# A change to a kernel

A Trainium2 kernel in Tile for eight cores. Each change is traced through the code before it is run; then its result is given, and at the end why.

## The reference

~~~python
import numpy as np
import jax
import jax.numpy as jnp
def _softmax(x, axis=-1):
    return jax.nn.softmax(x, axis=axis)
def _gelu(x):
    return jax.nn.gelu(x, approximate=True)
def _silu(x):
    return jax.nn.silu(x)
def _sigmoid(x):
    return jax.nn.sigmoid(x)
def _layernorm(x, axis=-1, eps=1e-5):
    m = jnp.mean(x, axis=axis, keepdims=True)
    v = jnp.var(x, axis=axis, keepdims=True)
    return (x - m) / jnp.sqrt(v + eps)
def _scatter_add(tgt, idx, src, axis=0):
    return tgt.at[idx].add(src)
def _segment_sum(src, seg, n):
    return jax.ops.segment_sum(src, seg, n)
kernel_name = 'mk_conv_preact_d1_conv_nchw256_8b64b0'
def setup_float32(seed: int = 0):
    np.random.seed(seed)
    _w = jnp.asarray
    def _rec_inputs():
        import jax
        import jax.numpy as jnp
        _gk = jax.random.key(0)
        x = 7.22e-05 + 1 * jax.random.normal(jax.random.fold_in(_gk, 1), (32, 256, 32, 32), jnp.float32)
        return x
    x = _rec_inputs()
    def _L0_conv_setup():
        import jax, jax.numpy as jnp
        import numpy as np
        N_HEADS = 8
        EMBED_C = 256
        OUT_C = 256
        MASK_CENTER = True
        def _to_multihead(t):
            B, C, S = t.shape
            return jnp.transpose(t.reshape(B, N_HEADS, C // N_HEADS, S), (0, 1, 3, 2))
        key = jax.random.key(0)
        ks = jax.random.split(key, 5)
        B, C, H, W = (32, 256, 32, 32)
        x = jax.random.normal(ks[0], (B, C, H, W), dtype=jnp.float32)
        s = 1.0 / np.sqrt(C)
        q_w = jax.random.normal(ks[1], (EMBED_C, C), dtype=jnp.float32) * s
        q_b = jax.random.normal(ks[2], (EMBED_C,), dtype=jnp.float32) * s
        kv_w = jax.random.normal(ks[3], (EMBED_C + OUT_C, C), dtype=jnp.float32) * s
        kv_b = jax.random.normal(ks[4], (EMBED_C + OUT_C,), dtype=jnp.float32) * s
        return {'x': x, 'q_w': q_w, 'q_b': q_b, 'kv_w': kv_w, 'kv_b': kv_b}
    _L0_conv_all = _L0_conv_setup()
    _L0_conv_in = {k: v for k, v in _L0_conv_all.items() if k in ('q_w', 'q_b', 'kv_w', 'kv_b', )}
    del _L0_conv_all
    return {
        "x": x,
        "L0_conv_q_w": _L0_conv_in["q_w"],
        "L0_conv_q_b": _L0_conv_in["q_b"],
        "L0_conv_kv_w": _L0_conv_in["kv_w"],
        "L0_conv_kv_b": _L0_conv_in["kv_b"],
    }
def reference_float32(x, L0_conv_q_w, L0_conv_q_b, L0_conv_kv_w, L0_conv_kv_b):
    import jax
    import jax.numpy as jnp
    def _L0_conv_ref(x, q_w, q_b, kv_w, kv_b):
        import jax, jax.numpy as jnp
        import numpy as np
        N_HEADS = 8
        EMBED_C = 256
        OUT_C = 256
        MASK_CENTER = True
        def _to_multihead(t):
            B, C, S = t.shape
            return jnp.transpose(t.reshape(B, N_HEADS, C // N_HEADS, S), (0, 1, 3, 2))
        B, C, H, W = x.shape
        S = H * W
        xf = x.reshape(B, C, S)
        q = jnp.einsum('oc,bcs->bos', q_w, xf) + q_b[None, :, None]
        kv = jnp.einsum('oc,bcs->bos', kv_w, xf) + kv_b[None, :, None]
        k, v = (kv[:, :EMBED_C], kv[:, EMBED_C:])
        q = _to_multihead(q)
        k = _to_multihead(k)
        v = _to_multihead(v)
        dk = k.shape[-1]
        mask = jnp.tril(jnp.ones((S, S), dtype=x.dtype), -int(MASK_CENTER))
        scores = jnp.einsum('bhqd,bhkd->bhqk', q, k) / jnp.sqrt(jnp.asarray(dk, x.dtype))
        scores = jnp.where(mask == 0, jnp.asarray(-10000.0, x.dtype), scores)
        attn = jax.nn.softmax(scores, axis=-1)
        attn = jnp.where(mask == 0, jnp.asarray(0.0, x.dtype), attn)
        out = jnp.einsum('bhqk,bhkd->bhqd', attn, v)
        out = jnp.transpose(out, (0, 1, 3, 2)).reshape(B, OUT_C, H, W)
        return out
    def _gn(v, G=32, eps=1e-5):
        B_, C_, H_, W_ = v.shape
        g = v.reshape(B_, G, C_ // G, H_, W_)
        m = jnp.mean(g, axis=(2, 3, 4), keepdims=True)
        s = jnp.var(g, axis=(2, 3, 4), keepdims=True)
        return ((g - m) / jnp.sqrt(s + eps)).reshape(v.shape)
    def _ln_c(v, eps=1e-6):
        m = jnp.mean(v, axis=1, keepdims=True)
        s = jnp.var(v, axis=1, keepdims=True)
        return (v - m) / jnp.sqrt(s + eps)
    def _ln_t(v, eps=1e-5):
        m = jnp.mean(v, axis=-1, keepdims=True)
        s = jnp.var(v, axis=-1, keepdims=True)
        return (v - m) / jnp.sqrt(s + eps)
    def _to_tokens(v):
        B_, C_, H_, W_ = v.shape
        return v.reshape(B_, C_, H_ * W_).transpose(0, 2, 1)
    def _from_tokens(t, like):
        B_, C_, H_, W_ = like.shape
        return t.transpose(0, 2, 1).reshape(B_, C_, H_, W_)
    x = x + _L0_conv_ref(_gn(x), L0_conv_q_w, L0_conv_q_b, L0_conv_kv_w, L0_conv_kv_b)
    return x
def setup_inputs():
    return {k: jnp.asarray(v).astype(jnp.bfloat16) for k, v in setup_float32(0).items()}
def reference(**inputs):
    out = reference_float32(**{k: v.astype(jnp.float32) for k, v in inputs.items()})
    return jax.tree.map(lambda v: v.astype(jnp.bfloat16), out)
~~~

## The kernel

This version passes the check below.

~~~python
import concourse.bass as bass
import concourse.tile as tile
from concourse import mybir
BF = mybir.dt.bfloat16
F32 = mybir.dt.float32
ALU = mybir.AluOpType
ACTF = mybir.ActivationFunctionType
def input_shard_spec():
    return {"x": (("core_a", "core_b", "hbm"), None, None, None)}
def kernel(tc, ins, outs):
    nc = tc.nc
    x = ins["x"]
    out = outs[0]
    NI = x.shape[0]
    S = 1024
    CH = 256
    NC = S // CH
    xv = x[:, :, :, :].rearrange("b (t p) h w -> b p t (h w)", p=128)
    ov = out[:, :, :, :].rearrange("(r b) (t p) h w -> b t p r (h w)", b=NI, p=128)
    scale = 1.0 / float(32.0) ** 0.5
    from contextlib import ExitStack
    with ExitStack() as es:
        cpool = es.enter_context(tc.sbuf_pool(name="const", bufs=1))
        rpool = es.enter_context(tc.sbuf_pool(name="recv", bufs=1))
        xpool = es.enter_context(tc.sbuf_pool(name="x", bufs=1))
        qkv = es.enter_context(tc.sbuf_pool(name="qkv", bufs=2))
        ppool = es.enter_context(tc.sbuf_pool(name="p", bufs=7))
        wk = es.enter_context(tc.sbuf_pool(name="wk", bufs=2))
        sps = es.enter_context(tc.psum_pool(name="sps", bufs=3))
        ops = es.enter_context(tc.psum_pool(name="ops", bufs=2))
        recv = [[rpool.tile([128, 8, S], BF, name=f"rv{b}_{t}") for t in range(2)] for b in range(NI)]
        cc = es.enter_context(
            tc.collective(
                replica_groups=[list(range(8))],
                shared_outs=[recv[b][t][:] for b in range(NI) for t in range(2)],
                sems=2 * NI - 1 + NC,
            )
        )
        xt = []
        for b in range(NI):
            xt.append(xpool.tile([128, 2, S], BF, name=f"x{b}"))
        nc.sync.dma_start(out=xt[0][:, 0, :], in_=xv[0][:, 0, :])
        nc.scalar.dma_start(out=xt[0][:, 1, :], in_=xv[0][:, 1, :])
        wq = ppool.tile([128, 2, 256], BF, name="wq", tag="pt")
        nc.sync.dma_start(out=wq[:], in_=ins["L0_conv_q_w"][:, :].rearrange("(t p) c -> p t c", p=128))
        wkv = ppool.tile([128, 4, 256], BF, name="wkv", tag="pt")
        nc.sync.dma_start(out=wkv[:], in_=ins["L0_conv_kv_w"][:, :].rearrange("(t p) c -> p t c", p=128))
        bqk = cpool.tile([128, 4], BF, name="bqk")
        nc.sync.dma_start(out=bqk[:, 0:2], in_=ins["L0_conv_q_b"][:].rearrange("(t p) -> p t", p=128))
        nc.sync.dma_start(out=bqk[:, 2:4], in_=ins["L0_conv_kv_b"][0:256].rearrange("(t p) -> p t", p=128))
        bv1 = cpool.tile([1, 256], BF, name="bv1")
        nc.sync.dma_start(out=bv1[:], in_=ins["L0_conv_kv_b"][256:512].rearrange("(o c) -> o c", o=1))
        for b in range(1, NI):
            nc.sync.dma_start(out=xt[b][:], in_=xv[b])
        E = mybir.EngineType
        es.enter_context(tc.manual_schedule(engines={E.PE, E.DVE, E.Activation, E.Pool}))
        ones = cpool.tile([128, 128], BF, name="ones")
        nc.vector.memset(ones[:], 1.0)
        wact = cpool.tile([128, 1], F32, name="wact")
        nc.scalar.activation(wact[:], ones[:, 0:1], ACTF.Exp)
        ident = cpool.tile([128, 128], BF, name="ident")
        nc.gpsimd.affine_select(out=ident[:], in_=ones[:, :128], pattern=[[-1, 128]], compare_op=ALU.is_equal,
                                fill=0.0, base=0, channel_multiplier=1)
        gmat = cpool.tile([128, 128], F32, name="gmat")
        nc.vector.memset(gmat[:], 0.125)
        nc.gpsimd.affine_select(out=gmat[:], in_=gmat[:], pattern=[[-8, 16], [0, 8]], compare_op=ALU.is_ge,
                                fill=0.0, base=0, channel_multiplier=1)
        nc.gpsimd.affine_select(out=gmat[:], in_=gmat[:], pattern=[[8, 16], [0, 8]], compare_op=ALU.is_ge,
                                fill=0.0, base=7, channel_multiplier=-1)
        neghalf = cpool.tile([128, 2], F32, name="neghalf")
        nc.vector.memset(neghalf[:], -0.5)
        wT = cpool.tile([128, 2, 768], BF, name="wT")
        for ct in range(2):
            tp = sps.tile([128, 768], BF, name="tp", tag="S")
            for o in range(6):
                src = wq[:, o, ct * 128 : ct * 128 + 128] if o < 2 else wkv[:, o - 2, ct * 128 : ct * 128 + 128]
                nc.tensor.transpose(tp[:, o * 128 : o * 128 + 128], src, ident[:])
            nc.scalar.copy(wT[:, ct, :], tp[:])
        bvb = cpool.tile([128, 256], BF, name="bvb")
        bp = sps.tile([128, 256], F32, name="bp", tag="S")
        nc.tensor.matmul(bp[:], lhsT=ones[0:1, 0:128], rhs=bv1[:], start=True, stop=True)
        nc.scalar.copy(bvb[:], bp[:])
        dones = cpool.tile([128, 32], BF, name="dones")
        dsel = cpool.tile([128, NC, 32], BF, name="dsel")
        rsel = cpool.tile([128, NC, 4, 32], BF, name="rsel")
        dinit = cpool.tile([128, CH], F32, name="dinit")
        nu = cpool.tile([128, 2], F32, name="nu")
        def late_consts():
            nc.vector.memset(dones[:], 1.0)
            nc.vector.memset(dinit[:], 1.0)
            rs = rsel[:].rearrange("p c h f -> p f c h")[:, 0]
            nc.vector.tensor_reduce(nu[:, 0:1], rs[:, 1:], op=ALU.add, axis=mybir.AxisListType.XY)
            nc.vector.tensor_reduce(nu[:, 1:2], rs, op=ALU.add, axis=mybir.AxisListType.XY)
            nc.vector.tensor_scalar(nu[:], nu[:], -1.0, 1.0, ALU.mult, ALU.add)
            nc.vector.tensor_scalar(dinit[:, 1:], dinit[:, 1:], nu[:, 1:2], None, ALU.mult)
            nc.vector.tensor_copy(dinit[:, 0:1], nu[:, 0:1])
        st_img = {}
        def norm_parts(b, xcuts=((0, 512), (512, 1024))):
            D = {"done": set()}
            st_img[b] = D
            def alloc():
                D["stats"] = wk.tile([128, 2, 2, 6], F32, name="stats")
                D["mv"] = wk.tile([128, 2, 2], F32, name="mv")
                D["q"] = [qkv.tile([128, S], BF, name=f"q{t}") for t in range(2)]
                D["k"] = [qkv.tile([128, S], BF, name=f"k{t}") for t in range(2)]
                D["v"] = qkv.tile([128, 8, 256], BF, name="v")
            def st(t, k):
                def f():
                    if t == 0 and k == 0:
                        alloc()
                    nc.vector.bn_stats(D["stats"][:, t, k, :], xt[b][:, t, k * 512 : k * 512 + 512])
                    if k == 1:
                        nc.vector.bn_aggr(D["mv"][:, t, :], D["stats"][:, t, :, :])
                return f
            def chain_a():
                mv = D["mv"]
                sq = wk.tile([128, 2], F32, name="sq")
                nc.vector.tensor_tensor(sq[:], mv[:, :, 0], mv[:, :, 0], ALU.mult)
                nc.vector.scalar_tensor_tensor(mv[:, :, 1], mv[:, :, 1], 1e-5, sq[:], ALU.add, ALU.add)
            def chain_b():
                mv = D["mv"]
                gp = aux()
                nc.tensor.matmul(gp[:, 0:4], lhsT=gmat[:], rhs=mv[:].rearrange("p a b -> p (a b)"), start=True, stop=True)
                gs = wk.tile([128, 2, 2], F32, name="gs")
                D["gs"] = gs
                nc.vector.tensor_copy(gs[:].rearrange("p a b -> p (a b)"), gp[:, 0:4])
                sq2 = wk.tile([128, 2], F32, name="sq2")
                nc.vector.tensor_tensor(sq2[:], gs[:, :, 0], gs[:, :, 0], ALU.mult)
                var = wk.tile([128, 2], F32, name="var")
                nc.vector.tensor_tensor(var[:], gs[:, :, 1], sq2[:], ALU.subtract)
                nc.vector.tensor_scalar(var[:], var[:], 1e-5, None, ALU.max)
                rstd = wk.tile([128, 2], F32, name="rstd")
                D["rstd"] = rstd
                nc.gpsimd.tensor_tensor(rstd[:], var[:], neghalf[:], ALU.pow)
            def xn(lo, hi):
                def f():
                    if lo == 0:
                        D["nmr"] = wk.tile([128, 2], F32, name="nmr")
                        nc.vector.scalar_tensor_tensor(D["nmr"][:], D["gs"][:, :, 0], -1.0, D["rstd"][:], ALU.mult, ALU.mult)
                        D["xn"] = qkv.tile([128, 2, S], BF, name="xn", bufs=1)
                    sl = slice(lo, hi)
                    for t in range(2):
                        nc.vector.tensor_scalar(D["xn"][:, t, sl], xt[b][:, t, sl], D["rstd"][:, t : t + 1],
                                                D["nmr"][:, t : t + 1], ALU.mult, ALU.add)
                return f
            return [st(0, 0), st(0, 1), st(1, 0), st(1, 1), chain_a, chain_b] + [xn(lo, hi) for lo, hi in xcuts]
        def aux():
            return ops.tile([128, 512], F32, name="aux", tag="od")
        def qk(b, which, t, lo, w=512, eng="v"):
            def f():
                D = st_img[b]
                D["done"].update(("qk"[which], t, i) for i in range(lo // 256, (lo + w) // 256))
                dst = D["q" if which == 0 else "k"][t]
                pp = aux()
                o = which * 256 + t * 128
                sl = slice(lo, lo + w)
                for ct in range(2):
                    nc.tensor.matmul(pp[:, :w], lhsT=wT[:, ct, o : o + 128], rhs=D["xn"][:, ct, sl],
                                     start=(ct == 0), stop=(ct == 1))
                bias = bqk[:, which * 2 + t : which * 2 + t + 1]
                if eng == "v":
                    nc.vector.tensor_scalar(dst[:, sl], pp[:, :w], bias, None, ALU.add)
                else:
                    nc.scalar.activation(dst[:, sl], pp[:, :w], ACTF.Identity, bias=bias)
            return f
        def vv(b, m):
            def f():
                D = st_img[b]
                D["done"].add(("v", m))
                pp = aux()
                for n in range(2):
                    kb = 2 * m + n
                    for ct in range(2):
                        nc.tensor.matmul(pp[:, n * 256 : n * 256 + 256], lhsT=D["xn"][:, ct, kb * 128 : kb * 128 + 128],
                                         rhs=wT[:, ct, 512:768], start=(ct == 0), stop=(ct == 1))
                nc.vector.tensor_tensor(D["v"][:, 2 * m : 2 * m + 2, :], pp[:].rearrange("p (a b) -> p a b", a=2),
                                        bvb[:].unsqueeze(1).broadcast_to([128, 2, 256]), ALU.add)
            return f
        zero = cpool.tile([128, 128], BF, name="zero")
        nc.vector.memset(zero[:], 0.0)
        def keep_warm():
            if cur.get("open"):
                od = cur["od"]
                nc.tensor.matmul(od[:, 0, :], lhsT=zero[:], rhs=wT[:, 0, 0:CH], start=False, stop=False,
                                 skip_group_check=True)
        def ensure(D, keys):
            while not all(k in D["done"] for k in keys):
                _, f, w = pq.pop(0)
                f()
                load[0] += w
        def emit_S(b, t, c, j):
            D = st_img[b]
            ensure(D, [("k", t, j), ("q", t, c)])
            Q, K = D["q"][t], D["k"][t]
            diag = j == c
            w = 384 if diag else 512
            pts = []
            for g in range(2):
                sp = sps.tile([128, 2, 512], F32, name="sp", tag="S")
                for i in range(2):
                    for u in range(2):
                        h = 2 * g + u
                        kb = 2 * j + i
                        r = slice(32 * h, 32 * h + 32)
                        lo, off = (256, 128) if diag and i == 1 else (i * 256, 0)
                        nc.tensor.matmul(sp[:, u, lo : lo + CH - off], lhsT=K[r, kb * 128 : kb * 128 + 128],
                                         rhs=Q[r, c * CH + off : c * CH + CH], start=True, stop=True)
                pt = ppool.tile([128, 2, 512], BF, name="pt")
                nc.scalar.activation(pt[:, :, :w], sp[:, :, :w], ACTF.Exp, scale=scale)
                if diag:
                    v = pt[:].rearrange("p u (i f) -> p u i f", i=2)[:, :, :, :128]
                    nc.gpsimd.affine_select(out=v, in_=v, pattern=[[0, 2], [0, 2], [1, 128]], compare_op=ALU.is_ge,
                                            fill=0.0, base=-1, channel_multiplier=-1)
                pts.append(pt)
            return pts
        cur = {}
        vq, pq, oq, fq, rq = [], [], [], [], []
        def emit_PV(slot, pts, now):
            b, t, c, j, first, last, direct = slot
            D = st_img[b]
            ensure(D, [("v", j)])
            V = D["v"]
            if first:
                cur["od"] = ops.tile([128, 2, CH], F32, name="od", tag="od")
            od = cur["od"]
            diag = j == c
            for kind in range(2):
                for i in range(2):
                    for h in range(4):
                        r = slice(32 * h, 32 * h + 32)
                        if kind == 0:
                            lhsT = V[:, 2 * j + i, 128 * t + 32 * h : 128 * t + 32 * h + 32]
                        else:
                            lhsT = dones[:] if direct else dsel[:, c, :]
                        lo, off = (256, 128) if diag and i == 1 else (i * 256, 0)
                        nc.tensor.matmul(od[r, kind, off:], lhsT=lhsT, rhs=pts[h // 2][:, h % 2, lo : lo + CH - off],
                                         start=(first and kind == 0 and i == 0), stop=(last and kind == 1 and i == 1),
                                         skip_group_check=True, tile_position=(0, 32 * h))
            cur["open"] = not last
            if not last:
                return
            if direct:
                cs = slice(c * CH, c * CH + CH)
                final = t == 1 and c == NC - 1
                G = {"od": od}
                if not final:
                    G["od"] = wk.tile([128, 2, CH], F32, name="odc", bufs=1)
                    nc.vector.tensor_copy(G["od"][:], od[:])
                def inv(n, w):
                    def f():
                        o = G["od"]
                        if n == 0:
                            G["rd"] = wk.tile([128, CH], F32, name="rd", tag="rec")
                            G["ot"] = wk.tile([128, CH], BF, name="otd", tag="dsb")
                            if c == 0:
                                nc.vector.tensor_scalar(o[:, 1, 0:1], o[:, 1, 0:1], 1.0, None, ALU.add)
                        nc.vector.reciprocal(G["rd"][:, n : n + w], o[:, 1, n : n + w])
                    return f
                def fin():
                    at = wk.tile([128, CH], BF, name="atd", tag="recb")
                    nc.vector.tensor_tensor(at[:], G["od"][:, 0, :], G["rd"][:], ALU.mult)
                    nc.vector.tensor_tensor(G["ot"][:], at[:], xt[b][:, t, cs], ALU.add)
                    sem = cc.sems[2 * b + t + c]
                    dst = recv[b][t][:, :, cs]
                    inc = cc.remote_dma_broadcast_einops(dst, G["ot"][:], remote_sem=sem, repeat="R p f -> S p R f")
                    cc.wait_inc(sem, inc, acquire=[dst])
                    nc.sync.dma_start(out=ov[b, t][:, :, cs], in_=dst)
                lag = 0 if final else 1
                fq.extend([(now, inv(0, 128), 1.0), (now + lag, inv(128, 128), 1.0), (now + lag, fin, 0.6)])
                return
            if c == 0:
                D["o", t] = wk.tile([128, NC, CH], BF, name="osb", bufs=3)
                D["d", t] = wk.tile([128, CH], F32, name="dsb")
            osb, dsb = D["o", t], D["d", t]
            nc.vector.tensor_copy(osb[:, c, :], od[:, 0, :])
            nc.vector.tensor_tensor(dsb[:], od[:, 1, :], dinit[:] if c == 0 else dsb[:], ALU.add)
            if c == NC - 1:
                G = {}
                def rcp(n):
                    def f():
                        if n == 0:
                            G["recb"] = wk.tile([128, CH], BF, name="recb")
                        sl = slice(n * 128, n * 128 + 128)
                        with nc.allow_low_precision("the reciprocal is rounded to bf16 for the broadcast matmul"):
                            nc.vector.reciprocal(G["recb"][:, sl], dsb[:, sl])
                        if n == 1:
                            rq.extend([(clock[0] + 1, rpb(0), 0.6), (clock[0] + 2, rpb(1), 0.6)])
                    return f
                def rpb(n):
                    def f():
                        rp = aux()
                        for i in range(2):
                            nc.tensor.matmul(rp[:, i * 256 : i * 256 + 256],
                                             lhsT=rsel[:, 2 * n + i].rearrange("p a b -> p (a b)"),
                                             rhs=G["recb"][:], start=True, stop=True)
                        o2 = osb[:, 2 * n : 2 * n + 2, :].rearrange("p c f -> p (c f)")
                        nc.vector.tensor_tensor(o2, o2, rp[:], ALU.mult)
                        sl = slice(n * 512, n * 512 + 512)
                        nc.gpsimd.tensor_tensor(o2, o2, xt[b][:, t, sl], ALU.add)
                        if n == 1:
                            oq.append((clock[0], send))
                    return f
                def send():
                    sem = cc.sems[2 * b + t]
                    inc = cc.remote_dma_broadcast_einops(recv[b][t][:], osb[:].rearrange("p c f -> p (c f)"), remote_sem=sem,
                                                         repeat="R p f -> S p R f")
                    cc.wait_inc(sem, inc, acquire=[recv[b][t][:]])
                    nc.sync.dma_start(out=ov[b, t], in_=recv[b][t][:])
                fq.extend([(now, rcp(0), 1.0), (now + 2, rcp(1), 1.0)])
        slots = []
        for b in range(NI):
            for t in range(2):
                direct = b == NI - 1 and t == 1
                for c in range(NC):
                    order = [c] + list(range(c))
                    for n, j in enumerate(order):
                        slots.append((b, t, c, j, n == 0, n == len(order) - 1, direct))
        parts = norm_parts(0, ((0, 256), (256, 512), (512, 1024)))
        for f in parts[:5]:
            f()
        parts[5]()
        for c in range(NC):
            nc.gpsimd.affine_select(out=rsel[:, c], in_=ones[:, :128].rearrange("p (a b) -> p a b", a=4),
                                    pattern=[[-32, 4], [0, 32]], compare_op=ALU.is_equal,
                                    fill=0.0, base=-c, channel_multiplier=1)
        nc.vector.memset(dsel[:], 0.0)
        for c in range(NC):
            nc.vector.memset(dsel[:, c, c : c + 1], 1.0)
        parts[6]()
        qk(0, 1, 0, 0, 256)()
        qk(0, 0, 0, 0, 256, "a")()
        parts[7]()
        extra = {0: [qk(0, 1, 0, 256, 256), qk(0, 0, 0, 256, 256), vv(0, 0)], 1: [parts[8], qk(0, 1, 0, 512)],
                 2: [qk(0, 0, 0, 512), vv(0, 1), late_consts], 3: [vv(0, 2)]}
        pq.append((4, vv(0, 3), 0.6))
        pq.extend([(5, qk(0, 1 - i % 2, 1, 512 * (i // 2)), 0.66) for i in range(4)])
        def plan(b, at):
            p = norm_parts(b)
            units = [qk(b, 1, 0, 0), qk(b, 0, 0, 0), vv(b, 0), qk(b, 1, 0, 512), qk(b, 0, 0, 512), vv(b, 1), vv(b, 2),
                     vv(b, 3), qk(b, 1, 1, 0), qk(b, 0, 1, 0), qk(b, 1, 1, 512), qk(b, 0, 1, 512)]
            def after_a():
                p[4]()
                pq.insert(0, (clock[0] + 2, after_b, 0.4))
            def after_b():
                p[5]()
                vq.insert(0, (clock[0] + 1, p[6], 0.5))
                vq.insert(1, (clock[0] + 1, last_xn, 0.5))
            def last_xn():
                p[7]()
                pq.extend([(clock[0] + 1, f, 0.65) for f in units])
            vq.extend([(at + i, f, 0.7) for i, f in enumerate(p[:4])])
            vq.append((at + 4, after_a, 0.2))
        LAG = 2
        pend = []
        load, clock = [0.0], [0]
        def take(q, n):
            for e in q:
                if e[0] <= n:
                    q.remove(e)
                    e[1]()
                    load[0] += e[2] if len(e) > 2 else 0.0
                    return True
            return False
        def pump_pe(n):
            clock[0] = n
            load[0] = max(0.0, load[0] - 1.8)
            for f in extra.get(n, []):
                f()
            if not (take(rq, n) or (load[0] < 1.5 and take(pq, n))):
                keep_warm()
        def pump_dve(n):
            while take(fq, n):
                pass
            while load[0] < 0.9 and take(vq, n):
                pass
            while take(oq, n):
                pass
        n = 0
        for slot in slots + [None] * LAG:
            if slot is not None:
                if n % 20 == (4 if n < 20 else 0) and n // 20 + 1 < NI:
                    plan(n // 20 + 1, n)
                b, t, c, j = slot[:4]
                pend.append((slot, emit_S(b, t, c, j)))
            pump_pe(n)
            if len(pend) > LAG or slot is None:
                sl = pend.pop(0)
                emit_PV(*sl, n)
                load[0] += 0.67 if sl[0][5] else 0.0
            pump_dve(n)
            n += 1
        while pq or vq or oq or fq or rq:
            pump_pe(n)
            pump_dve(n)
            n += 1
~~~

## The check

Each version is built for the chip and then run in the instruction-level simulator with its race detector on. The run must end, and the outputs must be finite and agree with the reference within bounds. A version can fail by a data race, a semaphore race, a deadlock, NaN or inf, wrong values, a read of memory that it has not written, or a refusal by the build. The simulator fills memory that was never written with NaN and refuses most reads of bytes that still belong to an earlier tile. Tile gives a tile its slot at its first write; tiles of one tag take their slots in the order in which the code first writes them, while other ready work may be reordered; a deadlock over slots is found when the kernel is built.

## Change 1, to the kernel above

~~~diff
--- before.py
+++ after.py
@@ -33,7 +33,7 @@
             tc.collective(
                 replica_groups=[list(range(8))],
                 shared_outs=[recv[b][t][:] for b in range(NI) for t in range(2)],
-                sems=2 * NI - 1 + NC,
+                sems=4 * NI + 1,
             )
         )
         xt = []
@@ -81,19 +81,18 @@
         nc.tensor.matmul(bp[:], lhsT=ones[0:1, 0:128], rhs=bv1[:], start=True, stop=True)
         nc.scalar.copy(bvb[:], bp[:])
         dones = cpool.tile([128, 32], BF, name="dones")
-        dsel = cpool.tile([128, NC, 32], BF, name="dsel")
-        rsel = cpool.tile([128, NC, 4, 32], BF, name="rsel")
-        dinit = cpool.tile([128, CH], F32, name="dinit")
-        nu = cpool.tile([128, 2], F32, name="nu")
+        dsel = cpool.tile([128, 2 * NC, 32], BF, name="dsel")
+        rsel = cpool.tile([128, 2 * NC, 4, 32], BF, name="rsel")
+        nu = cpool.tile([128, 4], F32, name="nu")
         def late_consts():
             nc.vector.memset(dones[:], 1.0)
-            nc.vector.memset(dinit[:], 1.0)
-            rs = rsel[:].rearrange("p c h f -> p f c h")[:, 0]
-            nc.vector.tensor_reduce(nu[:, 0:1], rs[:, 1:], op=ALU.add, axis=mybir.AxisListType.XY)
-            nc.vector.tensor_reduce(nu[:, 1:2], rs, op=ALU.add, axis=mybir.AxisListType.XY)
-            nc.vector.tensor_scalar(nu[:], nu[:], -1.0, 1.0, ALU.mult, ALU.add)
-            nc.vector.tensor_scalar(dinit[:, 1:], dinit[:, 1:], nu[:, 1:2], None, ALU.mult)
-            nc.vector.tensor_copy(dinit[:, 0:1], nu[:, 0:1])
+            rs = rsel[:].rearrange("p k h f -> p f k h")[:, 0]
+            for i in range(2):
+                nc.vector.tensor_reduce(nu[:, i : i + 1], rs[:, 4 * i : 4 * i + 4], op=ALU.add, axis=mybir.AxisListType.XY)
+            nc.vector.tensor_reduce(nu[:, 2:3], rs[:, 0:1], op=ALU.add, axis=mybir.AxisListType.XY)
+            nc.vector.tensor_reduce(nu[:, 3:4], rs[:, 4:6], op=ALU.add, axis=mybir.AxisListType.XY)
+            for i in (0, 1, 3):
+                nc.vector.tensor_scalar(nu[:, i : i + 1], nu[:, i : i + 1], -1.0, 1.0, ALU.mult, ALU.add)
         st_img = {}
         def norm_parts(b, xcuts=((0, 512), (512, 1024))):
             D = {"done": set()}
@@ -224,94 +223,95 @@
                 cur["od"] = ops.tile([128, 2, CH], F32, name="od", tag="od")
             od = cur["od"]
             diag = j == c
-            for kind in range(2):
-                for i in range(2):
+            for i in range(2):
+                lo, off = (256, 128) if diag and i == 1 else (i * 256, 0)
+                for h in range(4):
+                    r = slice(32 * h, 32 * h + 32)
+                    nc.tensor.matmul(od[r, 0, off:], lhsT=V[:, 2 * j + i, 128 * t + 32 * h : 128 * t + 32 * h + 32],
+                                     rhs=pts[h // 2][:, h % 2, lo : lo + CH - off], start=(first and i == 0), stop=False,
+                                     skip_group_check=True, tile_position=(0, 32 * h))
+            for i in range(2):
+                lo, off = (256, 128) if diag and i == 1 else (i * 256, 0)
+                for u in [0] if direct else range(off // 128, 2):
                     for h in range(4):
                         r = slice(32 * h, 32 * h + 32)
-                        if kind == 0:
-                            lhsT = V[:, 2 * j + i, 128 * t + 32 * h : 128 * t + 32 * h + 32]
+                        if direct:
+                            o, w, lhsT = od[r, 1, off:], CH - off, dones[:]
                         else:
-                            lhsT = dones[:] if direct else dsel[:, c, :]
-                        lo, off = (256, 128) if diag and i == 1 else (i * 256, 0)
-                        nc.tensor.matmul(od[r, kind, off:], lhsT=lhsT, rhs=pts[h // 2][:, h % 2, lo : lo + CH - off],
-                                         start=(first and kind == 0 and i == 0), stop=(last and kind == 1 and i == 1),
-                                         skip_group_check=True, tile_position=(0, 32 * h))
+                            o, w, lhsT = od[r, 1, 0:128], 128, dsel[:, 2 * c + u, :]
+                        p0 = lo if direct else lo + 128 * u - off
+                        nc.tensor.matmul(o, lhsT=lhsT, rhs=pts[h // 2][:, h % 2, p0 : p0 + w], start=False,
+                                         stop=(last and i == 1 and (direct or u == 1)), skip_group_check=True,
+                                         tile_position=(0, 32 * h))
             cur["open"] = not last
             if not last:
                 return
+            sem = cc.sems[sem_of[b, t, c]]
             if direct:
                 cs = slice(c * CH, c * CH + CH)
-                final = t == 1 and c == NC - 1
-                G = {"od": od}
-                if not final:
-                    G["od"] = wk.tile([128, 2, CH], F32, name="odc", bufs=1)
-                    nc.vector.tensor_copy(G["od"][:], od[:])
-                def inv(n, w):
-                    def f():
-                        o = G["od"]
-                        if n == 0:
-                            G["rd"] = wk.tile([128, CH], F32, name="rd", tag="rec")
-                            G["ot"] = wk.tile([128, CH], BF, name="otd", tag="dsb")
-                            if c == 0:
-                                nc.vector.tensor_scalar(o[:, 1, 0:1], o[:, 1, 0:1], 1.0, None, ALU.add)
-                        nc.vector.reciprocal(G["rd"][:, n : n + w], o[:, 1, n : n + w])
-                    return f
-                def fin():
-                    at = wk.tile([128, CH], BF, name="atd", tag="recb")
-                    nc.vector.tensor_tensor(at[:], G["od"][:, 0, :], G["rd"][:], ALU.mult)
-                    nc.vector.tensor_tensor(G["ot"][:], at[:], xt[b][:, t, cs], ALU.add)
-                    sem = cc.sems[2 * b + t + c]
-                    dst = recv[b][t][:, :, cs]
-                    inc = cc.remote_dma_broadcast_einops(dst, G["ot"][:], remote_sem=sem, repeat="R p f -> S p R f")
-                    cc.wait_inc(sem, inc, acquire=[dst])
-                    nc.sync.dma_start(out=ov[b, t][:, :, cs], in_=dst)
-                lag = 0 if final else 1
-                fq.extend([(now, inv(0, 128), 1.0), (now + lag, inv(128, 128), 1.0), (now + lag, fin, 0.6)])
+                rd = wk.tile([128, CH], F32, name="rd", bufs=1)
+                nc.vector.reciprocal(rd[:], od[:, 1, :])
+                at = wk.tile([128, CH], BF, name="atd", bufs=1)
+                nc.vector.tensor_tensor(at[:], od[:, 0, :], rd[:], ALU.mult)
+                nc.vector.tensor_tensor(at[:], at[:], xt[b][:, t, cs], ALU.add)
+                send(b, t, sem, cs, at[:])
                 return
-            if c == 0:
-                D["o", t] = wk.tile([128, NC, CH], BF, name="osb", bufs=3)
-                D["d", t] = wk.tile([128, CH], F32, name="dsb")
+            piece = piece_of(b, t, c)
+            n = len(piece)
+            c0 = piece[0]
+            if c == c0:
+                D["o", t] = wk.tile([128, 2, CH], BF, name="osb", bufs=5)
+                D["d", t] = wk.tile([128, 128], F32, name="dsb")
             osb, dsb = D["o", t], D["d", t]
-            nc.vector.tensor_copy(osb[:, c, :], od[:, 0, :])
-            nc.vector.tensor_tensor(dsb[:], od[:, 1, :], dinit[:] if c == 0 else dsb[:], ALU.add)
-            if c == NC - 1:
-                G = {}
-                def rcp(n):
-                    def f():
-                        if n == 0:
-                            G["recb"] = wk.tile([128, CH], BF, name="recb")
-                        sl = slice(n * 128, n * 128 + 128)
-                        with nc.allow_low_precision("the reciprocal is rounded to bf16 for the broadcast matmul"):
-                            nc.vector.reciprocal(G["recb"][:, sl], dsb[:, sl])
-                        if n == 1:
-                            rq.extend([(clock[0] + 1, rpb(0), 0.6), (clock[0] + 2, rpb(1), 0.6)])
-                    return f
-                def rpb(n):
-                    def f():
-                        rp = aux()
-                        for i in range(2):
-                            nc.tensor.matmul(rp[:, i * 256 : i * 256 + 256],
-                                             lhsT=rsel[:, 2 * n + i].rearrange("p a b -> p (a b)"),
-                                             rhs=G["recb"][:], start=True, stop=True)
-                        o2 = osb[:, 2 * n : 2 * n + 2, :].rearrange("p c f -> p (c f)")
-                        nc.vector.tensor_tensor(o2, o2, rp[:], ALU.mult)
-                        sl = slice(n * 512, n * 512 + 512)
-                        nc.gpsimd.tensor_tensor(o2, o2, xt[b][:, t, sl], ALU.add)
-                        if n == 1:
-                            oq.append((clock[0], send))
-                    return f
-                def send():
-                    sem = cc.sems[2 * b + t]
-                    inc = cc.remote_dma_broadcast_einops(recv[b][t][:], osb[:].rearrange("p c f -> p (c f)"), remote_sem=sem,
-                                                         repeat="R p f -> S p R f")
-                    cc.wait_inc(sem, inc, acquire=[recv[b][t][:]])
-                    nc.sync.dma_start(out=ov[b, t], in_=recv[b][t][:])
-                fq.extend([(now, rcp(0), 1.0), (now + 2, rcp(1), 1.0)])
+            nc.vector.tensor_copy(osb[:, c - c0, :], od[:, 0, :])
+            if c == c0:
+                v = [0, 1][c0 // 2] if n == 2 else 3
+                nc.vector.tensor_scalar(dsb[:], od[:, 1, 0:128], nu[:, v : v + 1], None, ALU.add)
+                if c == 0:
+                    nc.vector.tensor_tensor(dsb[:, 0:1], dsb[:, 0:1], nu[:, 2:3], ALU.add)
+            else:
+                nc.vector.tensor_tensor(dsb[:], od[:, 1, 0:128], dsb[:], ALU.add)
+            if c != piece[-1]:
+                return
+            G = {}
+            def rcp():
+                G["recb"] = wk.tile([128, 128], BF, name="recb")
+                with nc.allow_low_precision("the reciprocal is rounded to bf16 for the broadcast matmul"):
+                    nc.vector.reciprocal(G["recb"][:], dsb[:])
+                rq.append((clock[0] + 1, rpb, 0.7))
+            def rpb():
+                w = n * CH
+                rp = aux()
+                for i in range(2 * n):
+                    nc.tensor.matmul(rp[:, i * 128 : i * 128 + 128],
+                                     lhsT=rsel[:, 2 * c0 + i].rearrange("p a b -> p (a b)"),
+                                     rhs=G["recb"][:], start=True, stop=True)
+                o2 = osb[:, :n, :].rearrange("p c f -> p (c f)")
+                sl = slice(c0 * CH, c0 * CH + w)
+                nc.vector.tensor_tensor(o2, o2, rp[:, :w], ALU.mult)
+                nc.gpsimd.tensor_tensor(o2, o2, xt[b][:, t, sl], ALU.add)
+                oq.append((clock[0], lambda: send(b, t, sem, sl, o2)))
+            fq.append((now, rcp, 1.0))
+        pieces = {(b, t): [[0, 1], [2, 3]] for b in range(NI) for t in range(2)}
+        pieces[NI - 1, 1] = [[0, 1], [2], [3]]
+        sem_of = {}
+        for (b, t), ps in pieces.items():
+            for p in ps:
+                k = len(set(sem_of.values()))
+                for c in p:
+                    sem_of[b, t, c] = k
+        def piece_of(b, t, c):
+            return next(p for p in pieces[b, t] if c in p)
+        def send(b, t, sem, sl, src):
+            dst = recv[b][t][:, :, sl]
+            inc = cc.remote_dma_broadcast_einops(dst, src, remote_sem=sem, repeat="R p f -> S p R f")
+            cc.wait_inc(sem, inc, acquire=[dst])
+            nc.sync.dma_start(out=ov[b, t][:, :, sl], in_=dst)
         slots = []
         for b in range(NI):
             for t in range(2):
-                direct = b == NI - 1 and t == 1
                 for c in range(NC):
+                    direct = b == NI - 1 and t == 1 and c == NC - 1
                     order = [c] + list(range(c))
                     for n, j in enumerate(order):
                         slots.append((b, t, c, j, n == 0, n == len(order) - 1, direct))
@@ -319,13 +319,13 @@
         for f in parts[:5]:
             f()
         parts[5]()
-        for c in range(NC):
-            nc.gpsimd.affine_select(out=rsel[:, c], in_=ones[:, :128].rearrange("p (a b) -> p a b", a=4),
+        for k in range(2 * NC):
+            nc.gpsimd.affine_select(out=rsel[:, k], in_=ones[:, :128].rearrange("p (a b) -> p a b", a=4),
                                     pattern=[[-32, 4], [0, 32]], compare_op=ALU.is_equal,
-                                    fill=0.0, base=-c, channel_multiplier=1)
+                                    fill=0.0, base=-k, channel_multiplier=1)
         nc.vector.memset(dsel[:], 0.0)
-        for c in range(NC):
-            nc.vector.memset(dsel[:, c, c : c + 1], 1.0)
+        for k in range(2 * NC):
+            nc.vector.memset(dsel[:, k, k : k + 1], 1.0)
         parts[6]()
         qk(0, 1, 0, 0, 256)()
         qk(0, 0, 0, 0, 256, "a")()
~~~

### Trace

1. Inventory of hunks.
   - `sems` goes from 11 to `4 * NI + 1`.
   - `dsel` and `rsel` grow to 8 planes, `dinit` goes, `nu` gets 4 columns, and `late_consts` refills it.
   - `emit_PV` splits numerator and denominator loops; denominators use only `od[:, 1, 0:128]`, except in the direct slot.
   - The direct path becomes straight-line with `rd` and `atd` at `bufs=1`; `osb` (5 bufs), `dsb` and `recb` become per-piece.
   - `pieces`, `sem_of`, `piece_of` and `send` are new.
   - `direct` narrows to the last image, t=1, c=3; the `affine_select` and memset loops run 8 times.

2. Semaphores. 32 images over 8 cores give NI = 4, so `sems` = 17. `pieces` has 7 pairs with two pieces and one with three, also 17. `k = len(set(sem_of.values()))` is taken once per piece before its chunks are stored, so indices run 0..16. Does any semaphore serve two sends? Non-direct pieces send once, from `rpb`; [3] sends once, from the direct branch. Each send writes its own `recv[b][t][:, :, sl]` columns and waits with `acquire=[dst]`, the form the old `fin` used. No reuse exists.

3. Names. `emit_PV` uses `sem_of`, `piece_of` and `send`, defined after it but before the slot loop calls it. The inner `send` is removed, so no local shadows it. `osb`, `dsb`, `G`, `n`, `c0` and `sem` are fresh per call, so a delayed `rpb` keeps its own piece even after `D["o", t]` is replaced.

4. PSUM numerators. `od` is 2·256·4 = 2048 bytes, one bank. At the first slot j = c, i=0 has `off` 0 and `start=True` in each 32-partition quadrant h, clearing that quadrant's bits and writing `od[r, 0, 0:256]`. i=1 adds into columns 128..255. Is `od[r, 1, ...]` covered? The clear took the whole bank per quadrant, as the Trainium skill's PSUM page states, so the first denominator matmul without `start` overwrites and later ones add. There is one clear per quadrant per `od`, and all numerators are issued before denominators. TensorE matmuls finish in program order, which closes this.

5. Denominators by hand. Diagonal, i=0: u=0 reads pt columns 0:128 and u=1 reads 128:256. Diagonal, i=1: `range(1, 2)`, p0 = 256+128-128 = 256, reading 256:384, within the 384 columns the exp wrote. Off-diagonal, i=1: p0 = 256 and 384. `dsel[:, 2*c+u, :]` puts the sum in row 2c+u of each quadrant, zeros in the other 31, so all 128 partitions of columns 0:128 are written. Columns 128:256 stay unwritten; every non-direct reader takes `od[:, 1, 0:128]`. The direct slot writes [0:256] at i=0 and [128:256] at diagonal i=1, so its reader's full 256 are written.

6. `nu`. `rsel[p, k, h, :]` is one where p = 32h + k. Column 0 sums k 0..3, column 1 sums 4..7, column 3 sums 4..5; each becomes 1 minus that. Column 2 stays one at k=0. Piece [0,1] uses rows 0..3 with v=0; [2,3] uses 4..7 with v=1; the lone [2] uses 4,5 with v=3. Unused rows therefore hold 1 and their reciprocal is finite. Query 0 has an empty sum; `dsb[:, 0:1]` plus `nu[:, 2:3]` makes it 1. The direct slot has c=3, with no empty query, so dropping its +1 leaves no zero denominator.
   Order: `rsel` is emitted before the loop, `late_consts` in `pump_pe(2)`, and the first `emit_PV` later in trip n=2. `dones` is first read near n=79.

7. `rpb`. `rsel[:, 2*c0+i]` as 128×128 lhsT selects row 2c0+i of each quadrant of `recb` and spreads it over 32 partitions into `rp[:, 128i:128i+128]`. For n=2 that fills 512 columns, one bank; for n=1, 256, and only `rp[:, :w]` is read. Four `start=True` matmuls clear bits but not data, and none accumulates across columns. The multiply has one PSUM input; the GpSimd add has SBUF operands only.

8. Could the slot tags deadlock? `fq` drains fully in the same trip, so `dsb` is consumed at once. `recb` is read by `rpb` one trip later, as `rq` is taken first. `osb` has 5 slots, and a piece's send is emitted about a trip after the piece ends, well before the fifth next piece starts. `rd` and `atd` are each written once. The direct `od` is read immediately from PSUM, with `keep_warm` shut off by `cur["open"] = not last`.

9. Earlier `rq` work displaces `pq` work: can image 0's units be pushed past the single-buffered `xn` rewrite? n=4: `vv(0,3)`, load 0.6+0.67+1.0 = 2.27, `vq` skipped. n=5: `rpb`, load 1.17, `vq` skipped. n=6..9: four `qk` units, with stats at 6, 8 and 9. n=10: last stats and `after_a`. `xn` for image 1 comes about n=13, after all its old readers are emitted. Later images still have two `rpb` per ten slots, at 0.7 instead of 0.6, and a backlog delays `vq` too. Order holds, and `ensure` finds its units queued.

10. Space. `osb` falls from 6144 to 5120 bytes, `odc` (2048) and `dinit` (1024) vanish, and `dsb`, `recb` and `rec` shrink; `rsel` and `dsel` add 1280. The total falls. PSUM stays at 6+2 banks.

11. Direct arithmetic. `reciprocal(rd, od[:, 1, :])` and the multiply each have one PSUM input. The residual add is exactly in place on `at`, with matching shapes [128,256]. The engine behind `wait_inc` is not printed, but every core issues the sends in the same order.

12. Forecast. No fault follows from the printed lines. The riskiest access is the half-written denominator plane of `od`; it closes with `od[:, 1, 0:128]` in both non-direct reads and the bank-wide clear by `start=(first and i == 0)`. Residual doubt lies with 17 collective semaphores and the earlier sends.

Verdict before the run: it passes the check (chance of passing: 86 in 100).

### Result

The version passed the check.

## Why change 1 passed

A near version produced NaN or inf:

~~~text
concourse.bass_interp.WorkerFailure: Worker process crashed during simulation: 1 (exit code 1), 2 (exit code 1), 3 (exit code 1), 4 (exit code 1), 5 (exit code 1), 6 (exit code 1), 7 (exit code 1), 8 (exit code 1)
Worker 1 raised bass_rust.NonfiniteError: recb_3761 has 1024 nonfinite elements, 6.25%
(The other workers' errors are in this exception's `raised`, and on stderr.)
~~~

From that version to this one:

~~~diff
--- before.py
+++ after.py
@@ -84,5 +84,5 @@
         dsel = cpool.tile([128, 2 * NC, 32], BF, name="dsel")
         rsel = cpool.tile([128, 2 * NC, 4, 32], BF, name="rsel")
-        nu = cpool.tile([128, 3], F32, name="nu")
+        nu = cpool.tile([128, 4], F32, name="nu")
         def late_consts():
             nc.vector.memset(dones[:], 1.0)
@@ -91,5 +91,7 @@
                 nc.vector.tensor_reduce(nu[:, i : i + 1], rs[:, 4 * i : 4 * i + 4], op=ALU.add, axis=mybir.AxisListType.XY)
             nc.vector.tensor_reduce(nu[:, 2:3], rs[:, 0:1], op=ALU.add, axis=mybir.AxisListType.XY)
-            nc.vector.tensor_scalar(nu[:, 0:2], nu[:, 0:2], -1.0, 1.0, ALU.mult, ALU.add)
+            nc.vector.tensor_reduce(nu[:, 3:4], rs[:, 4:6], op=ALU.add, axis=mybir.AxisListType.XY)
+            for i in (0, 1, 3):
+                nc.vector.tensor_scalar(nu[:, i : i + 1], nu[:, i : i + 1], -1.0, 1.0, ALU.mult, ALU.add)
         st_img = {}
         def norm_parts(b, xcuts=((0, 512), (512, 1024))):
@@ -264,5 +266,6 @@
             nc.vector.tensor_copy(osb[:, c - c0, :], od[:, 0, :])
             if c == c0:
-                nc.vector.tensor_scalar(dsb[:], od[:, 1, 0:128], nu[:, c0 // 2 : c0 // 2 + 1], None, ALU.add)
+                v = [0, 1][c0 // 2] if n == 2 else 3
+                nc.vector.tensor_scalar(dsb[:], od[:, 1, 0:128], nu[:, v : v + 1], None, ALU.add)
                 if c == 0:
                     nc.vector.tensor_tensor(dsb[:, 0:1], dsb[:, 0:1], nu[:, 2:3], ALU.add)
~~~

The pass holds because the single-chunk piece `[2]` of image NI-1, t=1, gets its own column of `nu`. That is where the near version broke.

Its denominators come only from `dsel[:, 2 * c + u, :]` with c=2, so in each 32-partition quadrant rows 4 and 5 receive sums and the other 30 receive exact zeros. `nu` must therefore put 1 in every row but 4 and 5. `nu[:, 3:4]`, reduced from `rs[:, 4:6]` and turned into 1 minus the sum, does that; `v = [0, 1][c0 // 2] if n == 2 else 3` selects it.

The near version used `nu[:, c0 // 2 : c0 // 2 + 1]`, column 1, which is 0 in rows 4 to 7. Rows 6 and 7 then stayed 0 + 0 in `dsb`, and `nc.vector.reciprocal(G["recb"][:], dsb[:])` met zeros.

The message fits: 2 rows × 4 quadrants × 128 columns = 1024 of 128 × 128 = 16384 elements, 6.25%. The message names only `recb`; the row attribution follows from this count and the code.

Two-chunk pieces fill rows 0 to 3 or 4 to 7, and columns 0 and 1 match them. Piece `[3]` is direct and uses no `nu`. The deciding rule comes from the code: every row that enters the reciprocal needs a nonzero value.

On a chip. No chip run of this version is shown, and a pass in the simulator leaves that open.

The trace in hindsight. Step 6 decided it: "the lone [2] uses 4,5 with v=3".

Step 4 is false in "all numerators are issued before denominators": that holds only inside one `emit_PV` call. For c=1 the numerators of the slot j=0 follow the denominators of j=1; the single clear at `first and i == 0` still keeps the sums.

Step 8's "rd and atd are each written once" is false for `atd`: the multiply and the in-place add write it twice.

Step 9's "about n=13" is false: `after_b` runs at n=13, load 1.67 holds back n=14, and the halves of `xn` come at n=15 and n=16.

Step 11 rested on unprinted `wait_inc`; by default it executes nothing and holds no engine. The pass settles the doubt over 17 semaphores for the checker.

To carry over. When partial sums are packed into rows and the unused rows are padded before a reciprocal, check for each group size, including an odd single-chunk group, that the padding covers exactly the rows that no matmul fills with a sum.
